# Reordering the prologue of the SSD stage: front sequence and slots of batch 0, place of the channel Silu, pool and vector slot timing

A Trainium2 kernel in raw Bass, reviewed for correctness before it was run.

## The reference

~~~python
import numpy as np
import jax
import jax.numpy as jnp
def _softmax(x, axis=-1):
    return jax.nn.softmax(x, axis=axis)
def _gelu(x):
    return jax.nn.gelu(x, approximate=True)
def _silu(x):
    return jax.nn.silu(x)
def _sigmoid(x):
    return jax.nn.sigmoid(x)
def _layernorm(x, axis=-1, eps=1e-05):
    m = jnp.mean(x, axis=axis, keepdims=True)
    v = jnp.var(x, axis=axis, keepdims=True)
    return (x - m) / jnp.sqrt(v + eps)
def _scatter_add(tgt, idx, src, axis=0):
    return tgt.at[idx].add(src)
def _segment_sum(src, seg, n):
    return jax.ops.segment_sum(src, seg, n)
kernel_name = 'mk_hybrid_d1_jaxref_r8_d302f4'
def setup_inputs(seed: int=0):
    np.random.seed(seed)
    _w = jnp.asarray
    def _L0_attn_a_setup():
        import jax, jax.numpy as jnp
        import numpy as np
        B_, L_, D_MODEL = (2, 256, 256)
        EXPAND = 2
        D_IN = EXPAND * D_MODEL
        HEADS = 64
        HEAD_DIM = D_IN // HEADS
        STATE = 128
        NGROUPS = 1
        K = 4
        CONV_DIM = D_IN + 2 * NGROUPS * STATE
        PROJ = D_IN + CONV_DIM + HEADS
        CHUNK = 32
        EPS = 1e-05
        def _segsum(x):
            T = x.shape[-1]
            c = jnp.cumsum(x, axis=-1)
            seg = c[..., :, None] - c[..., None, :]
            return jnp.where(jnp.tril(jnp.ones((T, T), bool)), seg, -jnp.inf)
        def _ssd(x, dA, Bm, Cm):
            b, l, h, p = x.shape
            n = Bm.shape[-1]
            c = l // CHUNK
            rep = h // Bm.shape[2]
            Bh = jnp.repeat(Bm, rep, axis=2).reshape(b, c, CHUNK, h, n)
            Ch = jnp.repeat(Cm, rep, axis=2).reshape(b, c, CHUNK, h, n)
            x = x.reshape(b, c, CHUNK, h, p)
            dA = dA.reshape(b, c, CHUNK, h).transpose(0, 3, 1, 2)
            dA_cum = jnp.cumsum(dA, axis=-1)
            Lmat = jnp.exp(_segsum(dA))
            Y_diag = jnp.einsum('bcthn,bcshn,bhcts,bcshp->bcthp', Ch, Bh, Lmat, x)
            decay_states = jnp.exp(dA_cum[..., -1:] - dA_cum)
            states = jnp.einsum('bcshn,bhcs,bcshp->bchpn', Bh, decay_states, x)
            chunk_decay = jnp.exp(_segsum(jnp.pad(dA_cum[..., -1], ((0, 0), (0, 0), (1, 0)))))
            states = jnp.concatenate([jnp.zeros_like(states[:, :1]), states], axis=1)
            prev = jnp.einsum('bhzc,bchpn->bzhpn', chunk_decay, states)[:, :-1]
            Y_off = jnp.einsum('bcthn,bchpn,bhct->bcthp', Ch, prev, jnp.exp(dA_cum))
            return (Y_diag + Y_off).reshape(b, l, h, p)
        key = jax.random.key(seed)
        ks = jax.random.split(key, 4)
        return {'hidden_states': jax.random.normal(ks[0], (B_, L_, D_MODEL), jnp.float32), 'in_proj_w': jax.random.normal(ks[1], (PROJ, D_MODEL), jnp.float32) * 0.02, 'conv_w': jax.random.normal(ks[2], (CONV_DIM, K), jnp.float32) * 0.2, 'conv_b': jnp.zeros((CONV_DIM,), jnp.float32), 'dt_bias': jnp.ones((HEADS,), jnp.float32), 'A_log': jnp.log(jnp.arange(1, HEADS + 1, dtype=jnp.float32)), 'D': jnp.ones((HEADS,), jnp.float32), 'norm_w': jnp.ones((D_IN,), jnp.float32), 'out_proj_w': jax.random.normal(ks[3], (D_MODEL, D_IN), jnp.float32) * 0.02}
    _L0_attn_a_in = _L0_attn_a_setup()
    def _L0_attn_b_setup():
        import jax, jax.numpy as jnp
        import numpy as np
        import math
        D = 256
        H = 32
        HKV = 8
        HD = D // H
        ROPE_BASE = 10000.0
        def _rope_cache(T, hd, base=ROPE_BASE):
            theta = 1.0 / base ** (jnp.arange(0, hd, 2, dtype=jnp.float32) / hd)
            t = jnp.arange(T, dtype=jnp.float32)
            freqs = t[:, None] * theta[None, :]
            return (jnp.cos(freqs), jnp.sin(freqs))
        def _apply_rope(x, cos, sin):
            B, Hh, T, hd = x.shape
            x_ = x.reshape(B, Hh, T, hd // 2, 2)
            x1, x2 = (x_[..., 0], x_[..., 1])
            c = cos[None, None, :, :]
            s = sin[None, None, :, :]
            rx1 = x1 * c - x2 * s
            rx2 = x1 * s + x2 * c
            return jnp.stack([rx1, rx2], axis=-1).reshape(B, Hh, T, hd)
        key = jax.random.key(seed)
        ks = jax.random.split(key, 5)
        B, T = (1, 256)
        sc = 0.02
        return {'x': jax.random.normal(ks[0], (B, T, D), dtype=jnp.float32), 'wq': jax.random.normal(ks[1], (D, D), dtype=jnp.float32) * sc, 'wk': jax.random.normal(ks[2], (HKV * HD, D), dtype=jnp.float32) * sc, 'wv': jax.random.normal(ks[3], (HKV * HD, D), dtype=jnp.float32) * sc, 'wo': jax.random.normal(ks[4], (D, D), dtype=jnp.float32) * sc}
    _L0_attn_b_in = _L0_attn_b_setup()
    def _L0_ffn_setup():
        import jax, jax.numpy as jnp
        import numpy as np
        E, H, I = (8, 256, 512)
        TOP_K = 1
        B, S = (1, 256)
        key = jax.random.key(seed)
        ks = jax.random.split(key, 7)
        std = 0.02
        return {'hidden_states': jax.random.normal(ks[0], (B, S, H), dtype=jnp.float32), 'router_w': jax.random.normal(ks[1], (E, H), dtype=jnp.float32) * std, 'gate_up_proj': jax.random.normal(ks[2], (E, H, 2 * I), dtype=jnp.float32) * std, 'down_proj': jax.random.normal(ks[3], (E, I, H), dtype=jnp.float32) * std, 'shared_gate_w': jax.random.normal(ks[4], (H, I), dtype=jnp.float32) * std, 'shared_up_w': jax.random.normal(ks[5], (H, I), dtype=jnp.float32) * std, 'shared_down_w': jax.random.normal(ks[6], (I, H), dtype=jnp.float32) * std}
    _L0_ffn_in = _L0_ffn_setup()
    _d = {'L0_attn_a_hidden_states': _L0_attn_a_in['hidden_states'], 'L0_attn_a_in_proj_w': _L0_attn_a_in['in_proj_w'], 'L0_attn_a_conv_w': _L0_attn_a_in['conv_w'], 'L0_attn_a_conv_b': _L0_attn_a_in['conv_b'], 'L0_attn_a_dt_bias': _L0_attn_a_in['dt_bias'], 'L0_attn_a_A_log': _L0_attn_a_in['A_log'], 'L0_attn_a_D': _L0_attn_a_in['D'], 'L0_attn_a_norm_w': _L0_attn_a_in['norm_w'], 'L0_attn_a_out_proj_w': _L0_attn_a_in['out_proj_w'], 'L0_attn_b_wq': _L0_attn_b_in['wq'], 'L0_attn_b_wk': _L0_attn_b_in['wk'], 'L0_attn_b_wv': _L0_attn_b_in['wv'], 'L0_attn_b_wo': _L0_attn_b_in['wo'], 'L0_ffn_router_w': _L0_ffn_in['router_w'], 'L0_ffn_gate_up_proj': _L0_ffn_in['gate_up_proj'], 'L0_ffn_down_proj': _L0_ffn_in['down_proj'], 'L0_ffn_shared_gate_w': _L0_ffn_in['shared_gate_w'], 'L0_ffn_shared_up_w': _L0_ffn_in['shared_up_w'], 'L0_ffn_shared_down_w': _L0_ffn_in['shared_down_w']}
    _x0 = _d['L0_attn_a_hidden_states']
    _d['L0_attn_a_hidden_states'] = jax.random.normal(jax.random.fold_in(jax.random.key(seed), 1), (4, 256, 256), dtype=_x0.dtype)
    del _x0
    return _d
def reference(L0_attn_a_hidden_states, L0_attn_a_in_proj_w, L0_attn_a_conv_w, L0_attn_a_conv_b, L0_attn_a_dt_bias, L0_attn_a_A_log, L0_attn_a_D, L0_attn_a_norm_w, L0_attn_a_out_proj_w, L0_attn_b_wq, L0_attn_b_wk, L0_attn_b_wv, L0_attn_b_wo, L0_ffn_router_w, L0_ffn_gate_up_proj, L0_ffn_down_proj, L0_ffn_shared_gate_w, L0_ffn_shared_up_w, L0_ffn_shared_down_w):
    def _L0_attn_a_ref(hidden_states, in_proj_w, conv_w, conv_b, dt_bias, A_log, D, norm_w, out_proj_w):
        import jax, jax.numpy as jnp
        import numpy as np
        B_, L_, D_MODEL = (2, 256, 256)
        EXPAND = 2
        D_IN = EXPAND * D_MODEL
        HEADS = 64
        HEAD_DIM = D_IN // HEADS
        STATE = 128
        NGROUPS = 1
        K = 4
        CONV_DIM = D_IN + 2 * NGROUPS * STATE
        PROJ = D_IN + CONV_DIM + HEADS
        CHUNK = 32
        EPS = 1e-05
        def _segsum(x):
            T = x.shape[-1]
            c = jnp.cumsum(x, axis=-1)
            seg = c[..., :, None] - c[..., None, :]
            return jnp.where(jnp.tril(jnp.ones((T, T), bool)), seg, -jnp.inf)
        def _ssd(x, dA, Bm, Cm):
            b, l, h, p = x.shape
            n = Bm.shape[-1]
            c = l // CHUNK
            rep = h // Bm.shape[2]
            Bh = jnp.repeat(Bm, rep, axis=2).reshape(b, c, CHUNK, h, n)
            Ch = jnp.repeat(Cm, rep, axis=2).reshape(b, c, CHUNK, h, n)
            x = x.reshape(b, c, CHUNK, h, p)
            dA = dA.reshape(b, c, CHUNK, h).transpose(0, 3, 1, 2)
            dA_cum = jnp.cumsum(dA, axis=-1)
            Lmat = jnp.exp(_segsum(dA))
            Y_diag = jnp.einsum('bcthn,bcshn,bhcts,bcshp->bcthp', Ch, Bh, Lmat, x)
            decay_states = jnp.exp(dA_cum[..., -1:] - dA_cum)
            states = jnp.einsum('bcshn,bhcs,bcshp->bchpn', Bh, decay_states, x)
            chunk_decay = jnp.exp(_segsum(jnp.pad(dA_cum[..., -1], ((0, 0), (0, 0), (1, 0)))))
            states = jnp.concatenate([jnp.zeros_like(states[:, :1]), states], axis=1)
            prev = jnp.einsum('bhzc,bchpn->bzhpn', chunk_decay, states)[:, :-1]
            Y_off = jnp.einsum('bcthn,bchpn,bhct->bcthp', Ch, prev, jnp.exp(dA_cum))
            return (Y_diag + Y_off).reshape(b, l, h, p)
        b, l, _ = hidden_states.shape
        proj = hidden_states @ in_proj_w.T
        gate = proj[..., :D_IN]
        xBC = proj[..., D_IN:D_IN + CONV_DIM]
        dt = proj[..., D_IN + CONV_DIM:]
        xp = jnp.pad(xBC, ((0, 0), (K - 1, 0), (0, 0)))
        conv = conv_b + sum((conv_w[:, i] * xp[:, i:i + l, :] for i in range(K)))
        xBC = jax.nn.silu(conv)
        x = xBC[..., :D_IN].reshape(b, l, HEADS, HEAD_DIM)
        Bm = xBC[..., D_IN:D_IN + NGROUPS * STATE].reshape(b, l, NGROUPS, STATE)
        Cm = xBC[..., D_IN + NGROUPS * STATE:].reshape(b, l, NGROUPS, STATE)
        dt = jax.nn.softplus(dt + dt_bias)
        A = -jnp.exp(A_log)
        y = _ssd(x * dt[..., None], dt * A, Bm, Cm)
        y = y + D[None, None, :, None] * x
        y = y.reshape(b, l, D_IN)
        hg = y * jax.nn.silu(gate)
        var = jnp.mean(hg * hg, axis=-1, keepdims=True)
        y = hg * jax.lax.rsqrt(var + EPS) * norm_w
        return y @ out_proj_w.T
    def _L0_attn_b_ref(x, wq, wk, wv, wo):
        import jax, jax.numpy as jnp
        import numpy as np
        import math
        D = 256
        H = 32
        HKV = 8
        HD = D // H
        ROPE_BASE = 10000.0
        def _rope_cache(T, hd, base=ROPE_BASE):
            theta = 1.0 / base ** (jnp.arange(0, hd, 2, dtype=jnp.float32) / hd)
            t = jnp.arange(T, dtype=jnp.float32)
            freqs = t[:, None] * theta[None, :]
            return (jnp.cos(freqs), jnp.sin(freqs))
        def _apply_rope(x, cos, sin):
            B, Hh, T, hd = x.shape
            x_ = x.reshape(B, Hh, T, hd // 2, 2)
            x1, x2 = (x_[..., 0], x_[..., 1])
            c = cos[None, None, :, :]
            s = sin[None, None, :, :]
            rx1 = x1 * c - x2 * s
            rx2 = x1 * s + x2 * c
            return jnp.stack([rx1, rx2], axis=-1).reshape(B, Hh, T, hd)
        B, T, _ = x.shape
        q = (x @ wq.T).reshape(B, T, H, HD).transpose(0, 2, 1, 3)
        k = (x @ wk.T).reshape(B, T, HKV, HD).transpose(0, 2, 1, 3)
        v = (x @ wv.T).reshape(B, T, HKV, HD).transpose(0, 2, 1, 3)
        cos, sin = _rope_cache(T, HD)
        q = _apply_rope(q, cos, sin)
        k = _apply_rope(k, cos, sin)
        rep = H // HKV
        k = jnp.repeat(k, rep, axis=1)
        v = jnp.repeat(v, rep, axis=1)
        scores = jnp.einsum('bhtd,bhsd->bhts', q, k) / math.sqrt(HD)
        mask = jnp.triu(jnp.full((T, T), -jnp.inf, dtype=scores.dtype), k=1)
        scores = scores + mask[None, None, :, :]
        attn = jax.nn.softmax(scores, axis=-1)
        y = jnp.einsum('bhts,bhsd->bhtd', attn, v)
        y = y.transpose(0, 2, 1, 3).reshape(B, T, D)
        return y @ wo.T
    def _L0_ffn_ref(hidden_states, router_w, gate_up_proj, down_proj, shared_gate_w, shared_up_w, shared_down_w):
        import jax, jax.numpy as jnp
        import numpy as np
        E, H, I = (8, 256, 512)
        TOP_K = 1
        B, S = (1, 256)
        orig_shape = hidden_states.shape
        x = hidden_states.reshape(-1, H)
        T = x.shape[0]
        logits = x @ router_w.T
        top_vals, top_idx = jax.lax.top_k(logits, TOP_K)
        scores = jnp.full_like(logits, -jnp.inf)
        scores = scores.at[jnp.arange(T)[:, None], top_idx].set(top_vals)
        scores = jax.nn.sigmoid(scores.astype(jnp.float32)).astype(logits.dtype)
        xr = x[None, :, :] * scores.T[:, :, None]
        gate_up = jnp.einsum('eth,ehf->etf', xr, gate_up_proj)
        gate, up = jnp.split(gate_up, 2, axis=-1)
        routed = jnp.einsum('etf,efh->eth', up * jax.nn.silu(gate), down_proj)
        routed_sum = routed.sum(axis=0)
        shared = jax.nn.silu(x @ shared_gate_w) * (x @ shared_up_w) @ shared_down_w
        return (shared + routed_sum).reshape(orig_shape)
    x = L0_attn_a_hidden_states
    x = x + _L0_attn_a_ref(_layernorm(x, axis=-1), L0_attn_a_in_proj_w, L0_attn_a_conv_w, L0_attn_a_conv_b, L0_attn_a_dt_bias, L0_attn_a_A_log, L0_attn_a_D, L0_attn_a_norm_w, L0_attn_a_out_proj_w)
    x = x + _L0_ffn_ref(_layernorm(x, axis=-1), L0_ffn_router_w, L0_ffn_gate_up_proj, L0_ffn_down_proj, L0_ffn_shared_gate_w, L0_ffn_shared_up_w, L0_ffn_shared_down_w)
    x = x + _L0_attn_b_ref(_layernorm(x, axis=-1), L0_attn_b_wq, L0_attn_b_wk, L0_attn_b_wv, L0_attn_b_wo)
    x = x + _L0_ffn_ref(_layernorm(x, axis=-1), L0_ffn_router_w, L0_ffn_gate_up_proj, L0_ffn_down_proj, L0_ffn_shared_gate_w, L0_ffn_shared_up_w, L0_ffn_shared_down_w)
    return x
_drawn_inputs = setup_inputs
def setup_inputs(seed=0):
    import zlib
    import numpy as np
    out = dict(_drawn_inputs(seed))
    spreads = {'L0_attn_a_conv_b': (0.0, 0.1),
     'L0_attn_a_dt_bias': (1.0, 0.6),
     'L0_attn_a_D': (1.0, 0.2),
     'L0_attn_a_norm_w': (1.0, 0.2)}
    factors = {'L0_attn_a_A_log': 8.0,
     'L0_attn_b_wq': 8.0,
     'L0_attn_b_wk': 8.0,
     'L0_attn_b_wv': 3.699,
     'L0_attn_b_wo': 3.74,
     'L0_ffn_router_w': 3.608,
     'L0_ffn_gate_up_proj': 3.375,
     'L0_ffn_down_proj': 3.368}
    for name, (base, spread) in spreads.items():
        noise = np.random.default_rng([zlib.crc32(name.encode()), seed]).standard_normal(out[name].shape)
        drawn = base * np.exp(spread * noise) if base else spread * noise
        out[name] = jnp.asarray(drawn.astype(out[name].dtype))
    for name, factor in factors.items():
        out[name] = (out[name] * factor).astype(out[name].dtype)
    return out
~~~

## The kernel before

This version passed the check below.

Parts that the change does not touch are left out, as marked.

~~~python
from contextlib import ExitStack
import concourse.bass as bass
from concourse import mybir
from concourse.alu_op_type import AluOpType as ALU
F32 = mybir.dt.float32
BF16 = mybir.dt.bfloat16
I32 = mybir.dt.int32
U32 = mybir.dt.uint32
ACT = mybir.ActivationFunctionType
AX = mybir.AxisListType
P = 128
B, L, D = 4, 256, 256
TOK = B * L
NT = TOK // P
KD = D // P
EPS = 1e-5
E, FI = 8, 512
KF = FI // P
SHARED = E
NR = NT + E - 1
NJ = NT + NR
class Steps:
# ... lines 23 to 27 left out
def ffn_stage(nc, x, W, tag, load_behind=None, out=None):
    with ExitStack() as ctx:
        def sb(name, shape, dt=F32):
            return ctx.enter_context(nc.sbuf_tensor(tag + name, shape, dt))
        def ps(name, shape, dt=F32):
            return ctx.enter_context(nc.psum_tensor(tag + name, shape, dt))
        def sem(name):
            return ctx.enter_context(nc.semaphore(tag + name))
        C = W["consts"]
# ... lines 37 to 105 left out
        LOOP = range(NT + 4, NJ - 1)
        ORDER = ([("shared", t) for t in range(5)] + [("routed", r) for r in range(NR)]
                 + [("shared", t) for t in range(5, NT)])
        STEP_OF = {tile: j for j, tile in enumerate(ORDER)}
        LOOP = range(10, 18)
# ... lines 111 to 260 left out
        def _(act):
# ... lines 262 to 267 left out
            def step(j, s):
                u = s % 2
                if s < NJ:
                    act.wait_ge(gu_ready, j + 1)
                    if s >= 2:
                        act.wait_ge(h_ready, j - 1)
                    act.activation(sg[u][:, :], gu[u][:, 0:FI], ACT.Silu).then_inc(silu_ready, 1)
                if 1 <= s <= NJ:
                    act.wait_ge(hT_in_psum, j)
# ... lines 277 to 375 left out
H, HKV, HD = 32, 8, 8
G, HALF, REP = HKV // 2, 2, H // HKV
TS = L // P
ROWS = 64
TYPES = 6
QKV = (H + 2 * HKV) * HD
QK = (H + HKV) * HD
def attention_stage(nc, x, W, tag):
    with ExitStack() as ctx:
        def sb(name, shape, dt=F32):
            return ctx.enter_context(nc.sbuf_tensor(tag + name, shape, dt))
        def ps(name, shape, dt=F32):
            return ctx.enter_context(nc.psum_tensor(tag + name, shape, dt))
        def sem(name):
            return ctx.enter_context(nc.semaphore(tag + name))
        C = W["consts"]
        SB, FB, LAG = 3, 3, 2
# ... lines 393 to 405 left out
        V = [sb(f"V{i}", [P, TS, HKV, 32]) for i in range(3)]
# ... lines 407 to 443 left out
        BLOCKS = [(tt, kv, sbk) for tt in range(TS) for kv in range(HKV) for sbk in range(tt + 1)]
        NU = len(BLOCKS)
        ENDS = {b * NU + last + LAG: (HKV // 4) * TS * b + q for b in range(B)
                for q, last in enumerate(n for n, (tt, kv, sbk) in enumerate(BLOCKS) if kv % 4 == 3 and sbk == tt)}
        SLOTS = range(-1, B * NU + LAG + 4)
        SEQ = []
        def pieces(kind, b, t, who, slots_of_parts):
            SEQ.extend((kind, b, t, m, who, g) for m, g in enumerate(slots_of_parts))
        for nb in range(B):
# ... lines 453 to 473 left out
        GO = {g: [n for n, f in enumerate(SEQ) if f[5] == g] for g in SLOTS}
        NORM_AT = {-1: [1], **{(b - 1) * NU - 3: [b] for b in range(2, B)}}
        LATE_STATS = {(B - 1) * NU + 13 + t: t for t in range(NT - TS)}
# ... lines 477 to 601 left out
        def _(act):
# ... lines 603 to 610 left out
            def front(n):
# ... lines 612 to 626 left out
                if kind in ("qTa", "qTb"):
                    dst = qTa if kind == "qTa" else qTb[b % 2][:, :, :, :].rearrange("p g i n -> p (g i) n")
                    act.activation(dst[:, 8 * m:8 * m + 8, t * P:(t + 1) * P], src[:, :].bitcast(BF16).rearrange("p (g n) -> p g n", g=8), ACT.Copy).then_inc(tk, 1)
            for g in SLOTS:
                if 0 <= g < B * NU:
# ... lines 632 to 649 left out
        def _(pe):
            ident = C["ident"]
            def front(n):
# ... lines 653 to 664 left out
                if kind == "kT":
                    pe.wait_ge(tables_ready, 8)
                    pe.wait_ge(rows_ready, TS * b + t + 1)
                    out = dst[:, 0:G * P // 2].bitcast(BF16)
                    for g in range(G):
                        mm = pe.transpose(out[:, g * P:(g + 1) * P], ks[:, t, 2 * g:2 * g + 2, :].rearrange("p h r -> p (h r)"), identb[:, :])
                if kind in ("qTa", "qTb"):
                    if kind == "qTa":
                        pe.wait_ge(rows_ready, TS * b + t + 1)
                        pe.wait_ge(q1_copied, TS * b + t + 1)
                    else:
                        pe.wait_ge(max_rows_ready[t], b + 1)
                    out = dst[:, :].bitcast(BF16)
                    for g in range(8):
                        w = 8 * m + g
                        mm = pe.transpose(out[:, g * P:(g + 1) * P], qs[:, t, 2 * w:2 * w + 2, :].rearrange("p h r -> p (h r)"), identb[:, :])
                if kind == "max0":
# ... lines 682 to 684 left out
                    for w in range(2):
                        pair = 2 * m + w
                        out = dst[:, w * 256:(w + 1) * 256]
                        pe.matmul(out, qTa[:, pair, 0:P], kz[b % 2][:, pair // REP, :, 0:P], start=True, stop=False)
                        mm = pe.matmul(out, identb[:, :], hide[:, :, :], start=False, stop=True)
                if kind == "max1":
                    if m == 0:
                        pe.wait_ge(*take_no(place("qTa", b, 1, 1)))
                    pe.matmul(dst[:, :], qTa[:, m, P:2 * P], kz[b % 2][:, m // REP, :, :], start=True, stop=False)
                    mm = pe.matmul(dst[:, :].rearrange("p (h s) -> p h s", h=2)[:, :, P:2 * P], identb[:, :], hide[:, :, :], start=False, stop=True)
                mm.then_inc(front_in_psum, 1)
            def scores(g):
# ... lines 697 to 740 left out
            for g in SLOTS:
                if 0 <= g < B * NU:
                    scores(g)
                for n in GO[g][:1]:
                    front(n)
                if 0 <= g - LAG < B * NU:
                    weigh(g - LAG)
                for n in GO[g][1:]:
                    front(n)
                tail(g)
D_IN, HEADS, PD, NS, TAPS = 512, 64, 8, 128, 4
Q = 32
CB_ = D_IN // P
NB = CB_ + 2
NCH = L // Q
CPT = P // Q
HG = HEADS // CPT
PAD = TAPS - 1
def ssd_stage(nc, x, W, tag, load):
    sems = []
    with ExitStack() as ctx:
        def sb(name, shape, dt=F32):
            return ctx.enter_context(nc.sbuf_tensor(tag + name, shape, dt))
        def ps(name, shape, dt=F32):
            return ctx.enter_context(nc.psum_tensor(tag + name, shape, dt))
        def sem(name):
            sems.append(nc.alloc_semaphore(tag + name))
            return sems[-1]
        C = W["consts"]
# ... lines 770 to 773 left out
        xnT = sb("xnT", [P, KD, TOK])
        raw = sb("raw", [P, NB, PAD + L])
        conv = sb("conv", [P, NB, L])
        xT, BT = conv[:, 0:CB_, :], conv[:, CB_, :]
        CT = [sb(f"CT{i}", [P, L]) for i in range(2)]
        gates = sb("gates", [P, 2, TS, D_IN])
        gate = [gates[:, i, :, :] for i in range(2)]
        dt = sb("dt", [P, NT, HEADS])
        dA = sb("dA", [P, NT, HEADS])
        dAq = sb("dAq", [P, B * NCH, HG])
        decays = sb("decays", [P, 2, NT, HEADS])
        chdec = sb("chdec", [P, CPT, NT, HEADS])
        cbm = [sb(f"cbm{i}", [P, NCH, Q]) for i in range(2)]
# ... lines 787 to 793 left out
        S = [sb(f"S{i}", [P, D_IN]) for i in range(2)]
# ... lines 795 to 799 left out
        rms = sb("rms", [P, 1])
        yT = sb("yT", [P, CB_, P])
        Arow = sb("Arow", [P, HEADS])
        negA = sb("negA", [P, HEADS])
# ... lines 804 to 821 left out
        taken = {"act": sem("taken_by_act"), "dve": sem("taken_by_dve")}
        conv_ready = sem("conv_ready")
        channels_ready = sem("channels_ready")
        soft_ready = sem("soft_ready")
        dtT_ready = sem("dtT_ready")
# ... lines 827 to 832 left out
        exp_ready = sem("exp_ready")
        mix_ready = sem("mix_ready")
        state_in_psum = sem("state_in_psum")
        decayed = sem("decayed")
        state_ready = sem("state_ready")
        yoff_done = sem("yoff_done")
        ydiag_done = sem("ydiag_done")
        y_taken = sem("y_taken")
        y_summed = sem("y_summed")
        xdec_ready = sem("xdec_ready")
        y_ready = sem("y_ready")
        sq_ready = sem("sq_ready")
        msq_ready = sem("msq_ready")
        rms_ready = sem("rms_ready")
        yT_in_psum = sem("yT_in_psum")
        yT_ready = sem("yT_ready")
        out_in_psum = sem("out_in_psum")
        x_ready = sem("x_ready")
        wo_ready = sem("wo_ready")
        SEQ = ([("xnT", 0, 0, "act", -1)] + [("conv", 0, i, "act", -1) for i in range(NB // 2)]
               + [("xnT", 0, q, "act", -1) for q in range(1, NT // 2)] + [("dtT", 0, 0, "act", -1)]
               + [("gate", 0, t, "act", -1) for t in range(TS)] + [("dt", 0, 0, "dve", -1), ("decays", 0, 1, "act", -1)]
               + [("cb", 0, 0, "dve", -1)]
               + [(kind, 0, t, who, -1) for t in range(TS) for kind, who in (("xtok", "dve"), ("btok", "act"))]
               + [("decays", 0, 0, "act", 0)] + [("chdec", 0, c4 % CPT, "act", c4 - 1) for c4 in range(1, CPT + 1)])
        for nb in range(1, B):
            first = (nb - 1) * NCH
            SEQ += ([("conv", nb, i, "act", first + i) for i in range(NB // 2)] + [("gate", nb, t, "act", first + 4) for t in range(TS)]
                    + [("cb", nb, 0, "dve", first + 5)]
                    + [(kind, nb, t, who, first + 6 + t) for t in range(TS) for kind, who in (("xtok", "dve"), ("btok", "act"))])
        SEQ.sort(key=lambda f: f[4])
        GO = {g: [n for n, f in enumerate(SEQ) if f[4] == g] for g in range(-1, B * NCH + 4)}
        def take_no(n):
            who = SEQ[n][3]
            return taken[who], sum(f[3] == who for f in SEQ[:n + 1])
        def place(kind, b, t=0):
            return next(n for n, f in enumerate(SEQ) if f[:3] == (kind, b, t))
        NG = B * NCH
        SLOTS = range(-1, NG + 4)
        AHEAD = {g: (0, 1) if g == 0 else (g + 1,) if 0 < g < NG - 1 else () for g in SLOTS}
        def tile_at(g, after):
            T = (g - after) // CPT - 1
            return T if (g - after) % CPT == 0 and 0 <= T < NT else None
        block = ctx.enter_context(nc.Block())
        @block.sync
# ... lines 878 to 880 left out
        def _(pool):
# ... lines 882 to 891 left out
            def front(n):
                kind, b, t = SEQ[n][:3]
                if kind == "xtok":
                    T = TS * b + t
                    pool.wait_ge(xdt_ready, T + 1)
                    if T == 0:
                        pool.wait_ge(*take_no(place("decays", 0, 1)))
                    pool.tensor_tensor(xdec[T % 3][:, :].rearrange("p (h d) -> p h d", d=PD), xdt[T % 2][:, :].rearrange("p (h d) -> p h d", d=PD),
                                       decays[:, 1, T, :].unsqueeze(2).broadcast_to([P, HEADS, PD]), ALU.mult).then_inc(xdec_ready, 1)
            for g in SLOTS:
                g1 = g - 1
                if 0 <= g1 < NG and 1 <= g1 % NCH < NCH - 1:
                    b, c = g1 // NCH, g1 % NCH
                    pool.wait_ge(state_ready, b * (NCH - 1) + c)
                    if g1 <= CPT:
                        pool.wait_ge(*take_no(place("chdec", 0, c % CPT)))
                    dec = chdec[:, c % CPT, g1 // CPT, :].unsqueeze(2).broadcast_to([P, HEADS, PD])
                    pool.tensor_tensor(Sd[:, :].rearrange("p (h d) -> p h d", d=PD), S[c % 2][:, :].rearrange("p (h d) -> p h d", d=PD),
                                       dec, ALU.mult).then_inc(decayed, 1)
                if g == 0:
                    pool.wait_ge(dAq_ready, 1)
                for c in ((0, 1, 2) if g == 0 else (g + 2,)):
                    if 0 <= g and c < NG:
                        if c >= 2:
                            pool.wait_ge(seg_ready, c - 1)
                        pool.tensor_tensor(spread[c % 2][:, :, :], dAq[:, c, :].unsqueeze(2).broadcast_to([P, HG, Q]),
                                           C["tri"].unsqueeze(1).broadcast_to([P, HG, Q]), ALU.mult).then_inc(spread_ready, 1)
                T = tile_at(g, 0)
                if T is not None:
                    pool.wait_ge(y_summed, T + 1)
                    pool.tensor_tensor(y1[:, :], y1[:, :], gate[(T // TS) % 2][:, T % TS, :], ALU.mult).then_inc(y_ready, 1)
                for n in GO[g]:
                    front(n)
                T = tile_at(g, 2)
                if T is not None:
                    pool.wait_ge(msq_ready, T + 1)
                    pool.tensor_tensor(rms[:, :], msq[:, :], C["minus_half"][:, 0:1], ALU.pow).then_inc(rms_ready, 1)
        @block.vector
        def _(dve):
            own = Steps()
            dve.memset(W["zeros"], 0.0).then_inc(W["zeros_ready"], 1)
            for i, tiles in enumerate((range(TS), range(TS, NT))):
                for t in tiles:
                    if t % 2 == 0:
                        dve.wait_ge(W["loaded"]["x"][t // 2], 16)
                    dve.bn_stats(stats[:, t, :], x[:, t, :]).then_inc(dve_done, own.step())
                dve.wait_ge(dve_done, own.n)
                for t in tiles:
                    dve.bn_aggr(meanvar[:, t, :], stats[:, t, :]).then_inc(dve_done, own.step())
                dve.wait_ge(dve_done, own.n)
                dve.tensor_scalar(vareps[:, tiles.start:tiles.stop], meanvar[:, tiles.start:tiles.stop, 1], EPS, None, ALU.add).then_inc(var_ready, 1)
                dve.wait_ge(rstd_ready, i + 1)
                for t in tiles:
# ... lines 945 to 948 left out
            def front(n, late):
                kind, b, t = SEQ[n][:3]
                src = pf[n % 2]
                if kind == "dtT" and not late:
                    dve.wait_ge(soft_ready, 1)
                    dve.tensor_tensor(dtT[:, :], dtT[:, :], dtpos[:, :], ALU.add).then_inc(dtT_ready, 1)
                if kind == "conv" and late:
                    dve.wait_ge(*take_no(n))
                    for i in range(PAD):
                        for m in (2 * t, 2 * t + 1):
                            ins = dve.scalar_tensor_tensor(conv[:, m, :], raw[:, m, i:i + L], C["conv_w"][:, m * TAPS + i:m * TAPS + i + 1],
                                                           conv[:, m, :], ALU.mult, ALU.add)
                            if i < PAD - 1:
                                ins.then_inc(dve_done, own.step())
                            else:
                                ins.then_inc(conv_ready, 1)
                        if i < PAD - 1:
                            dve.wait_ge(dve_done, own.n)
                if kind == "dt" and not late:
                    dve.wait_ge(Arow_ready, 1)
                    dve.tensor_scalar(negA[:, :], Arow[:, :], -1.0, None, ALU.mult).then_inc(dve_done, own.step())
                    dve.wait_ge(dve_done, own.n)
                    dve.wait_ge(front_in_psum, n + 1)
                    dve.tensor_copy(dt[:, :, :].rearrange("p (u k) h -> p k u h", u=2),
                                    src[:, :].rearrange("p (k u h) -> p k u h", u=2, h=HEADS)).then_inc(take_no(n)[0], 1)
                    dve.wait_ge(*take_no(n))
                    dve.tensor_tensor(dA[:, :, :], dt[:, :, :], negA[:, :].unsqueeze(1).broadcast_to([P, NT, HEADS]), ALU.mult).then_inc(dA_ready, 1)
                    dve.wait_ge(dA_ready, 1)
                    for c4 in range(CPT):
# ... lines 978 to 982 left out
                    ins.then_inc(dAq_ready, 1)
                if kind == "cb" and not late:
                    dve.wait_ge(front_in_psum, n + 1)
                    for c4 in range(CPT):
# ... lines 987 to 993 left out
                if kind == "xtok" and not late:
                    T = TS * b + t
                    dve.wait_ge(front_in_psum, n + 1)
                    xt = src[:, :].rearrange("p (h d) -> p h d", d=PD)
                    if T >= 2:
                        dve.wait_ge(xbd_ready, T - 1)
                        dve.wait_ge(xdec_ready, T - 1)
                    dve.tensor_tensor(xdt[T % 2][:, :].rearrange("p (h d) -> p h d", d=PD), xt, dt[:, T, :].unsqueeze(2).broadcast_to([P, HEADS, PD]),
                                      ALU.mult).then_inc(xdt_ready, 1)
                    dve.tensor_tensor(xD[T % 3][:, :].rearrange("p (h d) -> p h d", d=PD), xt, C["D"].unsqueeze(2).broadcast_to([P, HEADS, PD]),
                                      ALU.mult).then_inc(take_no(n)[0], 1)
                if kind == "xtok" and late:
                    T = TS * b + t
                    dve.wait_ge(xdt_ready, T + 1)
                    if T == 0:
                        dve.wait_ge(prepared, 8)
                    src4 = xdt[T % 2][:, :].rearrange("p (g f d) -> p g f d", f=CPT, d=PD)
                    for c4 in range(CPT):
                        for h4 in range(CPT):
                            ins = dve.tensor_copy(xbd[T % 3][Q * h4:Q * h4 + Q, c4, :, h4, :], src4[Q * c4:Q * c4 + Q, :, h4, :])
                            if (c4, h4) != (CPT - 1, CPT - 1):
                                ins.then_inc(dve_done, own.step())
                    ins.then_inc(xbd_ready, 1)
            for g in SLOTS:
                if g == 0:
                    dve.wait_ge(W["loaded"]["ssd_out"], 16)
                    for k in range(CB_):
                        ins = dve.tensor_scalar(wo[:, k, :], wo[:, k, :], C["norm_w"][:, k:k + 1], None, ALU.mult)
                        if k < CB_ - 1:
                            ins.then_inc(dve_done, own.step())
                    ins.then_inc(wo_ready, 1)
                g1 = g - 1
                if 0 <= g1 < NG and g1 % NCH < NCH - 1:
                    b, c = g1 // NCH, g1 % NCH
                    no = b * (NCH - 1) + c + 1
                    dve.wait_ge(state_in_psum, no)
                    if g1 >= 1:
                        dve.wait_ge(yoff_done, g1)
                    if c == 0:
                        if b >= 1:
                            dve.wait_ge(decayed, b * (NCH - 2))
                        dve.tensor_copy(S[1][:, :], pst[:, :]).then_inc(state_ready, 1)
                    else:
                        dve.wait_ge(decayed, b * (NCH - 2) + c)
                        dve.tensor_tensor(S[(c + 1) % 2][:, :], Sd[:, :], pst[:, :], ALU.add).then_inc(state_ready, 1)
                for m in AHEAD[g]:
# ... lines 1040 to 1042 left out
                T = tile_at(g, 0)
                if T is not None:
                    dve.wait_ge(ydiag_done, CPT * (T + 1))
                    if T == 0:
                        dve.wait_ge(*take_no(place("decays", 0, 0)))
                    if T >= 1:
                        dve.wait_ge(yT_in_psum, T)
                        dve.wait_ge(sq_ready, T)
                    dve.tensor_tensor(y1[:, :].rearrange("p (h d) -> p h d", d=PD), pyo[:, :].rearrange("p (h d) -> p h d", d=PD),
                                      decays[:, 0, T, :].unsqueeze(2).broadcast_to([P, HEADS, PD]), ALU.mult).then_inc(dve_done, own.step())
                    dve.tensor_tensor(y2[:, :], xD[T % 3][:, :], pyd[:, :], ALU.add).then_inc(y_taken, 1)
                    dve.wait_ge(dve_done, own.n)
                    dve.wait_ge(y_taken, T + 1)
                    dve.tensor_tensor(y1[:, :], y1[:, :], y2[:, :], ALU.add).then_inc(y_summed, 1)
                T = tile_at(g, 2)
# ... lines 1058 to 1060 left out
                T = tile_at(g, 3)
                if T is not None:
                    dve.wait_ge(out_in_psum, T + 1)
                    dve.wait_ge(rms_ready, T + 1)
                    dve.scalar_tensor_tensor(x[:, T, :], pz[:, 0:D], rms[:, 0:1], x[:, T, :], ALU.mult, ALU.add).then_inc(x_ready, 1)
                    dve.wait_ge(x_ready, T + 1)
                    dve.bn_stats(W["stats"][:, T, :], x[:, T, :]).then_inc(dve_done, own.step())
                    dve.wait_ge(dve_done, own.n)
                    dve.bn_aggr(W["meanvar"][:, T, :], W["stats"][:, T, :]).then_inc(dve_done, own.step())
                for n in GO[g]:
                    front(n, False)
                    if g == -1:
                        front(n, True)
                for n in GO[g - 1] if g >= 1 else []:
                    front(n, True)
        @block.scalar
        def _(act):
            own = Steps()
            def front(n):
                kind, b, t, who, _ = SEQ[n]
                src = pf[n % 2]
                if who == "act":
                    act.wait_ge(front_in_psum, n + 1)
                    tk = take_no(n)[0]
                if kind == "xnT":
                    act.activation(xnT[:, :, t * L:(t + 1) * L], src[:, :].rearrange("p (k n) -> p k n", k=KD), ACT.Copy).then_inc(tk, 1)
                if (kind, b, t) == ("conv", 0, 0):
                    act.wait_ge(W["loaded"]["for_ssd"], 16)
                if kind == "dtT":
                    act.activation(Arow[:, :], C["A_log"], ACT.Exp).then_inc(Arow_ready, 1)
                    act.activation(dtabs[:, :], src[:, :], ACT.Abs, bias=C["dt_bias"]).then_inc(act_done, own.step())
                    act.activation(dtpos[:, :], src[:, :], ACT.Relu, bias=C["dt_bias"]).then_inc(tk, 1)
                    act.wait_ge(act_done, own.n)
                    act.activation(dtabs[:, :], dtabs[:, :], ACT.Exp, scale=-1.0).then_inc(act_done, own.step())
                    act.wait_ge(act_done, own.n)
                    act.activation(dtT[:, :], dtabs[:, :], ACT.Ln, bias=1.0).then_inc(soft_ready, 1)
                if kind == "conv":
                    s3 = src[:, :].rearrange("p (m n) -> p m n", m=2)
                    if b >= 1:
                        act.wait_ge(conv_ready, NB * b)
                        act.wait_ge(channels_ready, NB * b)
                        act.wait_ge(front_in_psum, place("btok", b - 1, TS - 1) + 1)
                    for i in range(2):
                        m = 2 * t + i
                        act.activation(conv[:, m, :], s3[:, i, :], ACT.Identity, bias=C["conv_b"][:, m:m + 1],
                                       scale=C["conv_w"][:, m * TAPS + PAD:m * TAPS + PAD + 1]).then_inc(act_done, own.step())
                    act.activation(raw[:, 2 * t:2 * t + 2, PAD:], s3, ACT.Copy).then_inc(tk, 1)
                    act.wait_ge(act_done, own.n)
                if kind == "gate":
                    act.activation(gate[b % 2][:, t, :], src[:, :], ACT.Silu).then_inc(tk, 1)
                    if t == 1:
                        for m in range(NB):
                            act.wait_ge(conv_ready, NB * b + m + 1)
                            dst = conv[:, m, :] if m <= CB_ else CT[b % 2][:, :]
                            act.activation(dst, conv[:, m, :], ACT.Silu).then_inc(channels_ready, 1)
                if kind == "decays":
                    act.activation(decays[:, t, :, :], src[:, :].rearrange("p (t h) -> p t h", t=NT), ACT.Exp).then_inc(tk, 1)
                if kind == "chdec":
                    act.activation(chdec[:, t, :, :], src[:, :].rearrange("p (t h) -> p t h", t=NT), ACT.Exp).then_inc(tk, 1)
                if kind == "btok":
                    T = TS * b + t
                    act.wait_ge(prepared, 8)
                    for c4 in range(CPT):
                        rows = slice(Q * c4, Q * c4 + Q)
                        ins = act.activation(Bz[T % 3][rows, c4, :], src[rows, 0:NS], ACT.Copy)
                        if c4 < CPT - 1:
                            ins.then_inc(act_done, own.step())
                    ins.then_inc(tk, 1)
            for g in SLOTS:
                for m in AHEAD[g]:
                    act.wait_ge(seg_ready, m + 1)
                    if m >= 3:
                        act.wait_ge(ydiag_done, m - 2)
                    act.activation(mix[m % 3][:, :, :], pseg[m % 2][:, :].rearrange("p (h t) -> p h t", t=Q), ACT.Exp).then_inc(exp_ready, 1)
                T = tile_at(g, 1)
                if T is not None:
# ... lines 1137 to 1140 left out
                T = tile_at(g, 2)
                if T is not None:
                    act.wait_ge(yT_in_psum, T + 1)
                    act.activation(yT[:, :, :], pz[:, :].rearrange("p (k n) -> p k n", k=CB_), ACT.Copy).then_inc(yT_ready, 1)
                for n in GO[g]:
                    front(n)
        @block.tensor
        def _(pe):
            ident = C["ident"]
            pe.wait_ge(W["loaded"]["common"], 16)
            def front(n):
                kind, b, t = SEQ[n][:3]
                dst = pf[n % 2]
                if n >= 2:
                    pe.wait_ge(*take_no(n - 2))
                if kind == "xnT":
                    for r in range(2):
                        pe.wait_ge(xn_ready, 2 * t + r + 1)
                        for k in range(KD):
                            mm = pe.transpose(dst[:, k * L + r * P:k * L + (r + 1) * P], xn[:, 2 * t + r, k * P:(k + 1) * P], ident)
                if kind == "dtT":
                    pe.wait_ge(W["loaded"]["ssd_in_rest"], 32)
                    pe.wait_ge(*take_no(place("xnT", 0, NT // 2 - 1)))
                    for u in range(2):
                        for k in range(KD):
                            mm = pe.matmul(dst[u * HEADS:(u + 1) * HEADS, :], W["ssd_in"][:, k, D_IN + NB * P:], xnT[:, k, u * 512:(u + 1) * 512],
                                           start=(k == 0), stop=(k == KD - 1))
                if kind == "conv":
                    if b == 0:
                        pe.wait_ge(W["loaded"]["ssd_in_xbc"], 16)
                        pe.wait_ge(*take_no(place("xnT", 0, 0)))
                    for i in range(2):
                        m = 2 * t + i
                        for k in range(KD):
                            mm = pe.matmul(dst[:, i * L:(i + 1) * L], W["ssd_in"][:, k, D_IN + m * P:D_IN + (m + 1) * P], xnT[:, k, b * L:(b + 1) * L],
                                           start=(k == 0), stop=(k == KD - 1))
                if kind == "gate":
                    for k in range(KD):
                        mm = pe.matmul(dst[:, :], xnT[:, k, (TS * b + t) * P:(TS * b + t + 1) * P], W["ssd_in"][:, k, 0:D_IN],
                                       start=(k == 0), stop=(k == KD - 1))
                if kind == "dt":
                    pe.wait_ge(dtT_ready, 1)
                    for q in range(NT // 2):
                        mm = pe.transpose(dst[:, q * P:(q + 1) * P], dtT[:, q * P:(q + 1) * P], ident)
                if kind in ("decays", "chdec"):
                    pe.wait_ge(W["loaded"]["for_ssd"], 16)
                    pe.wait_ge(dA_ready, 1)
                    lhsT = C["rows_of"][:, t * P:(t + 1) * P] if kind == "chdec" else C[("upto_t", "behind")[t]]
                    mm = pe.matmul(dst[:, :], lhsT, dA[:, :, :].rearrange("p t h -> p (t h)"), start=True, stop=True)
                if kind == "cb":
                    pe.wait_ge(channels_ready, NB * (b + 1))
                    for q in range(TS):
                        mm = pe.matmul(dst[:, q * P:(q + 1) * P], BT[:, q * P:(q + 1) * P], CT[b % 2][:, q * P:(q + 1) * P], start=True, stop=True)
                if kind == "xtok":
                    for k in range(CB_):
                        mm = pe.transpose(dst[:, k * P:(k + 1) * P], xT[:, k, t * P:(t + 1) * P], ident)
                if kind == "btok":
                    mm = pe.transpose(dst[:, 0:NS], BT[:, t * P:(t + 1) * P], ident)
                mm.then_inc(front_in_psum, 1)
            for g in SLOTS:
# ... lines 1201 to 1206 left out
                if 0 <= g1 < NG:
                    b, c = g1 // NCH, g1 % NCH
                    T, c4 = g1 // CPT, c % CPT
                    if c < NCH - 1:
                        no = b * (NCH - 1) + c
                        if c4 == 0:
                            pe.wait_ge(*take_no(place("btok", b, T % TS)))
                            pe.wait_ge(xdec_ready, T + 1)
                        if no >= 1:
                            pe.wait_ge(state_ready, no)
                        pe.matmul(pst[:, :], Bz[T % 3][:, c4, :], xdec[T % 3][:, :], start=True, stop=True).then_inc(state_in_psum, 1)
                for n in GO[g]:
                    front(n)
                if 0 <= g1 < NG:
# ... lines 1221 to 1223 left out
                    if c == 0:
                        pe.wait_ge(prepared, 2)
                        pe.matmul(pyo[rows, :], zerob[:, 0:Q], zerob[:, :], start=True, stop=True).then_inc(yoff_done, 1)
                    else:
                        pe.wait_ge(state_ready, b * (NCH - 1) + c)
                        pe.matmul(pyo[rows, :], CT[b % 2][:, c * Q:(c + 1) * Q], S[c % 2][:, :], start=True, stop=True).then_inc(yoff_done, 1)
                    pe.wait_ge(mix_ready, g1 + 1)
                    if c4 == 0:
# ... lines 1232 to 1236 left out
                T = tile_at(g, 1)
                if T is not None:
                    pe.wait_ge(y_ready, T + 1)
                    if T >= 1:
                        pe.wait_ge(x_ready, T)
                    for k in range(CB_):
                        mm = pe.transpose(pz[:, k * P:(k + 1) * P], y1[:, k * P:(k + 1) * P], ident)
                    mm.then_inc(yT_in_psum, 1)
                T = tile_at(g, 2)
                if T is not None:
                    pe.wait_ge(wo_ready, 1)
                    pe.wait_ge(yT_ready, T + 1)
                    for k in range(CB_):
                        mm = pe.matmul(pz[:, 0:D], yT[:, k, :], wo[:, k, :], start=(k == 0), stop=(k == CB_ - 1))
                    mm.then_inc(out_in_psum, 1)
    nc.clear_and_free_semaphores(sems)
COMMON = [("ident", P), ("ones", P), ("below", P), ("minus_half", NT), ("weigh", NT * E), ("steps", E * NT),
          ("upto", E * E), ("tile_no", NR * E)]
FOR_SSD = [("tri", Q), ("behind", P), ("upto_t", P), ("rows_of", CPT * P), ("A_log", HEADS), ("D", HEADS), ("dt_bias", 1),
           ("conv_w", NB * TAPS), ("conv_b", NB), ("norm_w", CB_)]
FOR_ATT = [("hide", P), ("cos", TS * QK), ("sin", TS * QK)]
LATE = 3
# ... lines 1259 to 1266 left out
def hybrid_layer(nc, hidden, ssd_in, ssd_out, qkv, wo, gate_up, down, router, common, for_ssd, for_att, out):
    slots_x = nc.dram_tensor("slots_x", [NR * P, D], F32).ap()
    slots_y = nc.dram_tensor("slots_y", [NR * P, D], F32).ap()
    with ExitStack() as ctx:
        def sb(stack, name, shape):
            return stack.enter_context(nc.sbuf_tensor(name, shape, F32))
        def sem(name):
            return ctx.enter_context(nc.semaphore(name))
# ... lines 1275 to 1285 left out
        C = views(common_sb, COMMON)
# ... lines 1287 to 1292 left out
        W = dict(**norm, consts=C, slots_x=slots_x, slots_y=slots_y, gate_up=gate_up_sb, router=router_sb)
        with ExitStack() as ssd_ctx:
            ssd_in_sb = sb(ssd_ctx, "ssd_in_sb", [P, KD, D_IN + NB * P + HEADS])
            ssd_out_sb = sb(ssd_ctx, "ssd_out_sb", [P, CB_, D])
            for_ssd_sb = sb(ssd_ctx, "for_ssd_sb", [P, width_of(FOR_SSD)])
            zeros = sb(ssd_ctx, "zeros", [P, D])
            def load_first(sp):
                sp.dma_start(x[:, 0:2, :], hidden[:, 0:2, :]).then_inc(loaded["x"][0], 16)
                sp.dma_start(common_sb[:, :], common).then_inc(loaded["common"], 16)
                xbc = slice(D_IN, D_IN + NB * P)
                sp.dma_start(ssd_in_sb[:, :, xbc], ssd_in[:, :, xbc]).then_inc(loaded["ssd_in_xbc"], 16)
                sp.dma_start(for_ssd_sb[:, :], for_ssd).then_inc(loaded["for_ssd"], 16)
# ... lines 1305 to 1345 left out
def kernel(**inputs):
# ... lines 1347 to 1355 left out
    tables = {
        "ident": np.eye(P), "ones": np.ones((P, P)), "below": k[:, None] < k[None, :],
        "minus_half": np.full((P, NT), -0.5),
        "weigh": np.tile(float(E) - np.arange(E), (P, NT)),
        "steps": np.tile(float(P) * np.arange(NT), (P, E)),
        "upto": np.tile((np.arange(E)[None, :] <= np.arange(E)[:, None]).reshape(-1), (P, 1)),
        "tile_no": np.tile(np.repeat(np.arange(float(NR)), E), (P, 1)),
        "tri": k[:, None] % Q <= np.arange(Q)[None, :],
        "behind": same & (k[:, None] > k[None, :]), "upto_t": same & (k[:, None] <= k[None, :]),
        "rows_of": np.concatenate([np.tile((k[:, None] // Q == q), (1, P)) for q in range(CPT)], 1),
# ... lines 1366 to 1373 left out
    tables.update({
        "A_log": np.tile(given("attn_a_A_log"), (P, 1)), "D": np.tile(given("attn_a_D"), (P, 1)),
        "dt_bias": np.tile(given("attn_a_dt_bias"), P // HEADS)[:, None],
# ... lines 1377 to 1396 left out
    for name, a in arrays.items():
        feed[name] = np.ascontiguousarray(a)
        args.append(nc.dram_tensor(name, feed[name].shape, mybir.dt.from_np(feed[name].dtype), kind="ExternalInput").ap())
    args.append(nc.dram_tensor("out", (P, NT, D), F32, kind="ExternalOutput").ap())
# ... lines 1401 to 1404 left out
~~~

## The change

The change shortens the prologue of the SSD stage so that the first chunk starts earlier. The `dt` transpose moves ahead of the gates, the Silu over the conv channels runs before the first gate is taken, and the token transposes of batch 0's second tile leave the prologue for slot 1. Pool takes its prologue fronts in slot 0, after the first spreads, and the scaling of `wo` by `norm_w` moves to slot 2, still well before the output projection needs it.

~~~diff
--- before.py
+++ after.py
@@ -850,11 +850,11 @@
         x_ready = sem("x_ready")
         wo_ready = sem("wo_ready")
         SEQ = ([("xnT", 0, 0, "act", -1)] + [("conv", 0, i, "act", -1) for i in range(NB // 2)]
                + [("xnT", 0, q, "act", -1) for q in range(1, NT // 2)] + [("dtT", 0, 0, "act", -1)]
-               + [("gate", 0, t, "act", -1) for t in range(TS)] + [("dt", 0, 0, "dve", -1), ("decays", 0, 1, "act", -1)]
-               + [("cb", 0, 0, "dve", -1)]
-               + [(kind, 0, t, who, -1) for t in range(TS) for kind, who in (("xtok", "dve"), ("btok", "act"))]
+               + [("dt", 0, 0, "dve", -1)] + [("gate", 0, t, "act", -1) for t in range(TS)]
+               + [("decays", 0, 1, "act", -1), ("cb", 0, 0, "dve", -1)]
+               + [(kind, 0, t, who, 2 * t - 1) for t in range(TS) for kind, who in (("xtok", "dve"), ("btok", "act"))]
                + [("decays", 0, 0, "act", 0)] + [("chdec", 0, c4 % CPT, "act", c4 - 1) for c4 in range(1, CPT + 1)])
         for nb in range(1, B):
             first = (nb - 1) * NCH
             SEQ += ([("conv", nb, i, "act", first + i) for i in range(NB // 2)] + [("gate", nb, t, "act", first + 4) for t in range(TS)]
@@ -919,9 +919,9 @@
                 T = tile_at(g, 0)
                 if T is not None:
                     pool.wait_ge(y_summed, T + 1)
                     pool.tensor_tensor(y1[:, :], y1[:, :], gate[(T // TS) % 2][:, T % TS, :], ALU.mult).then_inc(y_ready, 1)
-                for n in GO[g]:
+                for n in (GO[-1] + GO[0] if g == 0 else GO[g] if g > 0 else []):
                     front(n)
                 T = tile_at(g, 2)
                 if T is not None:
                     pool.wait_ge(msq_ready, T + 1)
@@ -1014,9 +1014,9 @@
                             if (c4, h4) != (CPT - 1, CPT - 1):
                                 ins.then_inc(dve_done, own.step())
                     ins.then_inc(xbd_ready, 1)
             for g in SLOTS:
-                if g == 0:
+                if g == 2:
                     dve.wait_ge(W["loaded"]["ssd_out"], 16)
                     for k in range(CB_):
                         ins = dve.tensor_scalar(wo[:, k, :], wo[:, k, :], C["norm_w"][:, k:k + 1], None, ALU.mult)
                         if k < CB_ - 1:
@@ -1078,8 +1078,13 @@
             own = Steps()
             def front(n):
                 kind, b, t, who, _ = SEQ[n]
                 src = pf[n % 2]
+                if (kind, t) == ("gate", 0):
+                    for m in range(NB):
+                        act.wait_ge(conv_ready, NB * b + m + 1)
+                        dst = conv[:, m, :] if m <= CB_ else CT[b % 2][:, :]
+                        act.activation(dst, conv[:, m, :], ACT.Silu).then_inc(channels_ready, 1)
                 if who == "act":
                     act.wait_ge(front_in_psum, n + 1)
                     tk = take_no(n)[0]
                 if kind == "xnT":
@@ -1107,13 +1112,8 @@
                     act.activation(raw[:, 2 * t:2 * t + 2, PAD:], s3, ACT.Copy).then_inc(tk, 1)
                     act.wait_ge(act_done, own.n)
                 if kind == "gate":
                     act.activation(gate[b % 2][:, t, :], src[:, :], ACT.Silu).then_inc(tk, 1)
-                    if t == 1:
-                        for m in range(NB):
-                            act.wait_ge(conv_ready, NB * b + m + 1)
-                            dst = conv[:, m, :] if m <= CB_ else CT[b % 2][:, :]
-                            act.activation(dst, conv[:, m, :], ACT.Silu).then_inc(channels_ready, 1)
                 if kind == "decays":
                     act.activation(decays[:, t, :, :], src[:, :].rearrange("p (t h) -> p t h", t=NT), ACT.Exp).then_inc(tk, 1)
                 if kind == "chdec":
                     act.activation(chdec[:, t, :, :], src[:, :].rearrange("p (t h) -> p t h", t=NT), ACT.Exp).then_inc(tk, 1)
~~~

## The check

The check is the build for the chip, then a run in the instruction-level simulator with its race detector on. The run must end, and the outputs must be finite and agree with the reference within bounds. The ways it can end:

A. it passes
B. a data race: two accesses to the same memory (SBUF, PSUM or DRAM) that nothing orders, a PSUM bank conflict among them
C. a semaphore race: a wait that different increments can meet, or an increment or clear that is not ordered with a wait and can change what the wait sees
D. deadlock or hang: instructions wait on each other for ever, whether the build finds the cycle, the simulator stops, or the run times out
E. NaN or inf turns up in an output or on the way
F. wrong values: finite, but they differ from the reference by more than the check allows
G. a read of memory that was never written or still holds another tile's data, or an access out of bounds
H. the build refuses the kernel: no space, an operand or instruction that the hardware rules do not allow, or a check of the builder such as low-precision accumulation
I. the chip stops the program with an error

## The review, before the run

**Sequence after the sort** (`NB`=6, `NT`=8, `TS`=2, `CPT`=4, `NCH`=8)
- Slot -1: 0 xnT0, 1–3 conv(0,0..2), 4–6 xnT1..3, 7 dtT, 8 dt, 9 gate(0,0), 10 gate(0,1), 11 decays(0,1), 12 cb0, 13 xtok(0,0), 14 btok(0,0).
- Slot 0: 15 decays(0,0), 16 chdec1, 17 conv(1,0).
- Slot 1: 18 xtok(0,1), 19 btok(0,1), 20 chdec2, 21 conv(1,1).

The new slot `2 * t - 1` puts tile 1's xtok and btok in slot 1. Batch 1's first conv stays at `first + i` = 0. So conv(1,0) now precedes btok(0,1); before the change every batch-0 xtok and btok was in slot -1.

**Least trusted place: Activation's conv front for b=1**
- Before it writes `conv`, Activation runs `act.wait_ge(front_in_psum, place("btok", b - 1, TS - 1) + 1)`. For b=1, `place("btok", 0, 1)` is 19, so front 17 needs `front_in_psum` ≥ 20.
- The PE increments `front_in_psum` once per front, in SEQ order. Reaching 20 requires front 19.
- Every PE front starts with `if n >= 2: pe.wait_ge(*take_no(n - 2))`. Front 19 therefore waits for the take of front 17.
- That take is the increment on `act.activation(raw[:, 2 * t:2 * t + 2, PAD:], s3, ACT.Copy).then_inc(tk, 1)`, which comes after the wait for 20 in the same Activation front.
- The PE finishes front 18, which needs only take 16, so `front_in_psum` stops at 19. Activation holds at ≥ 20 and the PE holds on the take of 17. Neither has another way forward.
- The vector engine joins in: its late conv front in slot 1 waits on `take_no(17)`.

The wait guards a real hazard. Batch 1's conv overwrites `xT` and `BT`, which xtok(0,1) and btok(0,1) still have to transpose. Dropping the wait would give a race or wrong values in place of the hang.

**Does anything earlier fail first?**
- dt at 8: the PE waits for take 6 and `dtT_ready`. Vector raises that after `soft_ready`, which Activation raises in front 7. Safe.
- gate(0,0) at 9: Activation's Silu waits for `conv_ready` 1..6. Vector produces them in the late fronts of 1–3, before its front 8, with no dependency on a gate. Safe.
- gate(0,1) at 10 reuses `pf[0]` after the vector take of front 8. `take_no` counts by engine, so the reorder renumbers consistently.
- decays(0,1) at 11 needs `dA_ready`, raised in vector's front 8. cb at 12 needs `channels_ready` ≥ 6, raised in Activation's front 9. Both are ordered.
- xtok(0,0) reads silued channels after the PE's cb wait. btok(0,0) is taken after `prepared`.
- Pool in slot 0 issues spreads 0 and 1, waits for `seg_ready` ≥ 1, issues spread 2, then makes xdec for T=0 after `xdt_ready` ≥ 1 and the take of decays(0,1). The PE's first state matmul in slot 1 waits for `xdec_ready` ≥ 1, so no cycle arises there.
- `wo` at slot 2: its first use is the out projection for T=0 at slot 6, behind `wo_ready`. Safe in itself.
- Semaphores: `front_in_psum` has one incrementing engine, each `taken` semaphore has one, and `channels_ready` only Activation. No new mixed increments.
- Shapes, dtypes, allocation and arithmetic are unchanged, so a build refusal or a numeric failure has no new source.

Batches 1 and 2 keep btok at `first + 6 + t`, before the next batch's conv. Only the batch 0 to batch 1 handover is broken, and it lies on every run's path.

Chances: A 2%, B 2%, C 1%, D 93%, E 0.5%, F 0.5%, G 0.5%, H 0.3%, I 0.2%.

Forecast: D.

## The result

The version deadlocked.

~~~text
DeadlockException: Deadlock detected!
simulate(): machine quiescent with 23 timeline(s) still parked — deadlock:
  core 0 I-1046: parked on SemWait { wait: SyncWait { sync_type: semaphore, id: 122, ant_name: Some("ssd_front_in_psum"), wait_mode: sem_ge_imm, wait_value: Some(20), wait_reg: None }, receive_overhead_ns: 8 }
  core 0 I-1047: parked on DeviceAcquire { device: Engine { engine: Activation, component: WAIT_STAGE }, role: OTHER, parts: DeviceParts { mask: 65535, mode: 0 } }
  core 0 I-1048: parked on DeviceAcquire { device: Engine { engine: Activation, component: WAIT_STAGE }, role: OTHER, parts: DeviceParts { mask: 65535, mode: 0 } }
  core 0 I-1050: parked on DeviceAcquire { device: Engine { engine: Activation, component: WAIT_STAGE }, role: OTHER, parts: DeviceParts { mask: 65535, mode: 0 } }
  core 0 I-1451: parked on DeviceAcquire { device: Engine { engine: PE, component: WAIT_STAGE }, role: OTHER, parts: DeviceParts { mask: 65535, mode: 0 } }
  core 0 I-1451: parked on SemWait { wait: SyncWait { sync_type: semaphore, id: 123, ant_name: Some("ssd_taken_by_act"), wait_mode: sem_ge_imm, wait_value: Some(15), wait_reg: None }, receive_overhead_ns: 29 }
  core 0 I-1454: parked on DeviceAcquire { device: Engine { engine: PE, component: WAIT_STAGE }, role: OTHER, parts: DeviceParts { mask: 65535, mode: 0 } }
  core 0 I-2461: parked on SemWait { wait: SyncWait { sync_type: semaphore, id: 97, ant_name: Some("barrier_Pool_Activation_PE_DVE_SP_release"), wait_mode: sem_ge_imm, wait_value: Some(1), wait_reg: None }, receive_overhead_ns: 0 }
  core 0 I-385: parked on SemWait { wait: SyncWait { sync_type: semaphore, id: 135, ant_name: Some("ssd_exp_ready"), wait_mode: sem_ge_imm, wait_value: Some(3), wait_reg: None }, receive_overhead_ns: 7 }
  core 0 I-387: parked on DeviceAcquire { device: Engine { engine: DVE, component: WAIT_STAGE }, role: OTHER, parts: DeviceParts { mask: 65535, mode: 0 } }
  core 0 I-388: parked on DeviceAcquire { device: Engine { engine: DVE, component: WAIT_STAGE }, role: OTHER, parts: DeviceParts { mask: 65535, mode: 0 } }
  core 0 I-390: parked on DeviceAcquire { device: Engine { engine: DVE, component: WAIT_STAGE }, role: OTHER, parts: DeviceParts { mask: 65535, mode: 0 } }
  core 0 I-391: parked on DeviceAcquire { device: Engine { engine: DVE, component: WAIT_STAGE }, role: OTHER, parts: DeviceParts { mask: 65535, mode: 0 } }
  core 0 I-393: parked on DeviceAcquire { device: Engine { engine: DVE, component: WAIT_STAGE }, role: OTHER, parts: DeviceParts { mask: 65535, mode: 0 } }
[cut]
~~~

## The repair

A later version passed the same check. Against the failing version:

~~~diff
--- before.py
+++ after.py
@@ -847,19 +847,19 @@
         yT_in_psum = sem("yT_in_psum")
         yT_ready = sem("yT_ready")
         out_in_psum = sem("out_in_psum")
         x_ready = sem("x_ready")
         wo_ready = sem("wo_ready")
         SEQ = ([("xnT", 0, 0, "act", -1)] + [("conv", 0, i, "act", -1) for i in range(NB // 2)]
                + [("xnT", 0, q, "act", -1) for q in range(1, NT // 2)] + [("dtT", 0, 0, "act", -1)]
                + [("dt", 0, 0, "dve", -1)] + [("gate", 0, t, "act", -1) for t in range(TS)]
                + [("decays", 0, 1, "act", -1), ("cb", 0, 0, "dve", -1)]
-               + [(kind, 0, t, who, 2 * t - 1) for t in range(TS) for kind, who in (("xtok", "dve"), ("btok", "act"))]
+               + [(kind, 0, t, who, t - 1) for t in range(TS) for kind, who in (("xtok", "dve"), ("btok", "act"))]
                + [("decays", 0, 0, "act", 0)] + [("chdec", 0, c4 % CPT, "act", c4 - 1) for c4 in range(1, CPT + 1)])
         for nb in range(1, B):
             first = (nb - 1) * NCH
             SEQ += ([("conv", nb, i, "act", first + i) for i in range(NB // 2)] + [("gate", nb, t, "act", first + 4) for t in range(TS)]
                     + [("cb", nb, 0, "dve", first + 5)]
                     + [(kind, nb, t, who, first + 6 + t) for t in range(TS) for kind, who in (("xtok", "dve"), ("btok", "act"))])
         SEQ.sort(key=lambda f: f[4])
         GO = {g: [n for n, f in enumerate(SEQ) if f[4] == g] for g in range(-1, B * NCH + 4)}
         def take_no(n):
~~~

## Why

The cause is one slot number in `SEQ`: `[(kind, 0, t, who, 2 * t - 1) ...]`. It sends `xtok` and `btok` of batch 0's second tile to slot 1. The first conv front of batch 1 has `first = (nb - 1) * NCH` = 0, so `("conv", 1, 0, "act", 0)` sits in slot 0 and now comes before them.

**Numbers after the stable sort**
- Slot -1 holds fronts 0 to 14, ending with xtok(0,0) at 13 and btok(0,0) at 14.
- Slot 0 holds decays(0,0) 15, chdec 16 and conv(1,0) 17.
- Slot 1 begins with xtok(0,1) 18 and btok(0,1) 19.

**Code order on the two engines**
- On Activation, front 17 first passes `act.wait_ge(front_in_psum, n + 1)`, which asks for 18. It then meets `act.wait_ge(front_in_psum, place("btok", b - 1, TS - 1) + 1)`, which for b = 1 asks for 19 + 1 = 20. Only after that comes the take of front 17: the increment on the `raw` copy, `ACT.Copy).then_inc(tk, 1)`.
- On the PE, each front adds one to `front_in_psum`, in `SEQ` order. Front 18 needs only take 16, so the count reaches 19. Front 19 begins with `pe.wait_ge(*take_no(n - 2))`, the take of front 17, ahead of the transpose that would bring the count to 20.

So Activation, inside front 17, waits for the PE's front 19. The PE, at the head of front 19, waits for a copy that stands after Activation's wait. Neither can move.

**The tool's message fits.** I-1046 is parked on `ssd_front_in_psum` at 20. I-1451 is parked on `ssd_taken_by_act` at 15. The fronts up to 17 that Activation takes are 0 to 7, 9, 10, 11, 14, 15, 16 and 17, which is 15. The wait for 15 is therefore `take_no(17)`, at the head of the PE's front 19.

The vector engine is a victim. I-385 waits for `ssd_exp_ready` at 3. `AHEAD[0]` is `(0, 1)`, so Activation's third Exp lies in slot 1, behind the front where it is stuck.

Before the change, btok(0,1) was front 16 and conv(1,0) front 19. The wait asked for 17 and was always met when Activation reached it.

**The repair** changes `2 * t - 1` to `t - 1`. Tile 1 goes to slot 0, and because its entries stand earlier in the list than decays(0,0), the stable sort gives xtok(0,1) 15, btok(0,1) 16, decays(0,0) 17, chdec 18 and conv(1,0) 19. The wait asks for 17, but Activation has already waited for 20 in the same front, so it cannot block.

This cures the fault. The guard against overwriting `conv` while the PE still transposes `xT` and `BT` stays in place, and the order now agrees with it. Deleting the wait would only silence the deadlock: batch 1's first conv front would write `conv[:, m, :]` for m = 0 and 1 with nothing ordering it after the `xtok` transposes of tile 1 (not run).

The other parts of the change have nothing to do with it: the earlier `dt` front, the channel Silu before the first gate, Pool's `GO[-1] + GO[0]`, and `wo` at slot 2. All remain in the version that passed.

The shown part of the message does not say which engine holds the barrier wait I-2461, and the list of parked timelines is cut.

## On a chip

It would hang on a chip too, because the two semaphore waits are in the code itself and each needs an increment that stands behind the other. The Trainium skill, page "Debugging Trainium Hangs", names semaphore waits that cannot be satisfied as a cause of kernel hangs; no chip run is shown.

## The review in hindsight

The forecast and the cause were both right. The deciding step was to number the fronts after the sort and put them into the wait: "front 17 needs `front_in_psum` ≥ 20", set against the PE's `take_no(n - 2)` at front 19. The tool printed the same 20, and its 15 is that take.

The review also saw that the wait guards a real overwrite, so that dropping it would be no repair. The repair kept it.

One small flaw: "The vector engine joins in: its late conv front in slot 1 waits on `take_no(17)`". The vector engine never got that far. In its slot 1, `for m in AHEAD[g]:` comes before the fronts, and the run shows it parked on `ssd_exp_ready` at 3. The body of that loop is left out above, so the exact wait could not be read there, but the loop's place in front of the late fronts is visible. The verdict did not rest on this.

## What to carry to other kernels

When an entry of a shared work sequence moves to another slot, number the sequence again and recompute every wait whose value is looked up by position. For each such wait, check that the awaited entry comes before the waiting one, or at least that its producer does not first need a buffer the waiter has yet to release. With two buffers in rotation, a consumer that waits for an entry two places ahead, before it frees its own, closes a cycle. Keep the guard and correct the order: here the one-number change of slot passed with the wait left in.
